# Group-normalised, expert-routed convolution, SiLU, residual, then sign-weight convolution per image

A Trainium2 kernel in raw Bass, and a series of changes to it. Each change is traced through the code, then its result is given.

For each of 16 images the kernel group-normalises, mixes four expert kernels by a routing of the pooled channels, convolves, applies batch norm and SiLU, adds a residual, and normalises again for a convolution with the signs of the second weights. Image 0 is convolved directly in `pd`; later images use row transforms `V` and kernel rows `UM` and `U`, with products in `pb`, `pa` and `pe_`. The tensor engine issues the products, the scalar engine statistics, routing, SiLU and copies, the vector engine mixes and transforms, and the Pool engine the powers. Statistics of up to three images ahead run in `pc` and `ps` while an earlier image is convolved. Every engine follows a fixed program, and semaphores with running counts order the engines against each other.

## The inputs

The reference program's inputs, by name, type and shape:

~~~text
x: float32 [16, 128, 32, 32]
L0_conv_w_route: float32 [4, 128]
L0_conv_b_route: float32 [4]
L0_conv_w_experts: float32 [4, 128, 128, 3, 3]
L0_conv_bn_gamma: float32 [128]
L0_conv_bn_beta: float32 [128]
L0_conv_bn_mean: float32 [128]
L0_conv_bn_var: float32 [128]
L1_conv_W: float32 [128, 128, 3, 3]
~~~

## The kernel

This version passes the check below. Parts that the changes do not touch are left out, as marked.

~~~python
from contextlib import ExitStack
import numpy as np
import concourse.bass as bass
from concourse import mybir
F32 = mybir.dt.float32
F16 = mybir.dt.float16
I32 = mybir.dt.int32
ALU = mybir.AluOpType
ACT = mybir.ActivationFunctionType
B, C, H, W = 16, 128, 32, 32
E, K = 4, 3
HW = H * W
GSIZE = 4
PH = H + 2
KCO = K * C
BANK = 512
GN_EPS = 1e-5
BN_EPS = 1e-5
ACT_SCALE = 256.0
TILES, TROWS = H // 4, 4
POINTS = 6
M1, M2, P1, P2, P0, PINF = range(POINTS)
INVERSE_SCALE = -1.0 / 6.0
K_ZERO, K_INF = -1.5, -6.0
P1_SUM = 6.0
G0, G2, G1 = 0, 1, 2
KX_ORDER = (1, 0, 2)
KX_PLACE = {kx: n for n, kx in enumerate(KX_ORDER)}
DIRECT_PARTS = ((G1, 0, 1), (G1, 1, 3), (G0, 0, 3), (G2, 0, 3))
SLOT_ROW = {G0: 0, G1: 1, G2: 2}
TAP_ORDER = (4, 3, 5, 1, 0, 2, 7, 6, 8)
MID, IN = 0, 1
LAG = 3
CHAINS = B + LAG
LATE = 1
LAST_TILES = 6
LAST_ROWS = LAST_TILES * TROWS
LAST_REST = H - LAST_ROWS + 1
LAST_SCALE = 64.0
RING = 3
QUARTERS = 4
WARM = (40, 8, 15, 26)
FIRST_MIX = tuple((p, x) for p in range(4) for x in (1, 2, 3))
P_GAMMA, P_BETA, P_MEAN, P_VAR, P_WROUTE, P_BROUTE, P_COLS = 0, 1, 2, 3, 4, 8, 12
def build(nc, x, w_experts, w_sign, params, out):
# ... lines 46 to 49 left out
    with ExitStack() as ctx:
        def sb(name, shape, dt=F32):
            return ctx.enter_context(nc.sbuf_tensor(name, shape, dt))
        def psum(name, shape):
            return ctx.enter_context(nc.psum_tensor(name, shape, F32))
        def sem(name):
            return ctx.enter_context(nc.semaphore(name))
        X = sb("X", [C, B, PH, W])
        we = sb("we", [C, K, K, E, C])
        U = [sb(f"U{p}", [C, K, KCO]) for p in range(RING)]
        UM = [sb(f"UM{p}", [C, 4, KCO]) for p in range(2)]
# ... lines 61 to 64 left out
        V = [sb(f"V{p}", [C, TILES, POINTS, W]) for p in range(2)]
# ... lines 66 to 220 left out
        ND = 1
        DVE_RESIDUAL = (0, B - 1)
        def img(i):
            return X[:, i, 1:1 + H, :].rearrange("p h w -> p (h w)")
        def quarter(q):
            n = HW // QUARTERS
            return img(0)[:, q * n:(q + 1) * n]
        def flat(ap):
            return ap.rearrange("p a b -> p (a b)")
        def flat3(ap):
            return ap.rearrange("p t k w -> p (t k w)")
        def wait(eng, s, n):
            if n > 0:
                eng.wait_ge(s, n)
        def rank(t):
            return max(t - ND, 0)
        def mixes_before(t):
            return len(DIRECT_PARTS) * (E - 1) * min(t, ND) + (E - 1) * rank(t)
        def firsts_before(t):
            return len(DIRECT_PARTS) * min(t, ND) + rank(t)
        def kernel_part(u, part):
            slot, a, b = DIRECT_PARTS[part]
            return u[:, slot, a * C:b * C].rearrange("p (k n) -> p k n", k=b - a)
        def expert_part(e, part):
            slot, a, b = DIRECT_PARTS[part]
            return we[:, slot, a:b, e, :]
        def expert(e):
            return we[:].rearrange("p g k e n -> p (g k) e n")[:, :, e, :]
        def nine(u):
            return u[:].rearrange("p g (k n) -> p (g k) n", k=K)
        def tap_weights(row, kx):
            return row[:, KX_PLACE[kx] * C:(KX_PLACE[kx] + 1) * C]
        def direct_bank(i):
            return (pc, pd)[i + 2 - ND]
        def cols(c):
            return (IN if c < LAG else MID), (2 if c < B else 1)
        def small_bank(c):
            return pc[:, c - 1, :] if c in (1, 2) else ps[:]
        def in_one(c):
            return LAG <= c < CHAINS - 1
        def nm(c, k):
            return stats[:, c, k:k + 1]
        def spread(c, k):
            return stats[:, c, 3 - k:4 - k]
        def gstats(c, a, b, step=1):
            return small_bank(c)[:, 256 + 4 * c + a:256 + 4 * c + b:step]
        def gnm(c, k):
            return gstats(c, k, k + 1)
        def gvar(c, k):
            return gstats(c, 3 - k, 4 - k)
        def gnm_chain(c):
            return c + 1 if c < LAG else LAG + 1
        def logits(c):
            return flat3(pa[:])[:, 0:E] if c == 0 else small_bank(c)[:, 128 + E * c:128 + E * (c + 1)]
        def dma_added_before(i):
            return sum(1 for j in range(i % 2, i, 2) if j not in DVE_RESIDUAL)
        def h_before(i):
            return sum(1 for j in DVE_RESIDUAL if j < i)
# ... lines 279 to 285 left out
        def silus(i):
            return i + 1 + (i == B - 1)
        def his(i):
            return i + 2
        def plane(part, i):
            return part[i % 2][:, 0:HW].rearrange("p (h w) -> p h w", w=W)
        def last_points(part):
            n = LAST_TILES * POINTS * W
            return part[(B - 1) % 2][:, 0:n].rearrange("p (t k w) -> p t k w", k=POINTS, w=W)
# ... lines 295 to 297 left out
        def columns_to(c):
            return sum(cols(k)[1] - cols(k)[0] for k in range(1, c + 1))
        def mixed_to(part, x):
            return FIRST_MIX.index((part, x)) + 1
        def reach(k, first, last, size):
            return max(first, 1 - k), min(last, size + 1 - k)
# ... lines 304 to 306 left out
            def load(i):
                sp.dma_start(img(i), x_v[i, :, :]).then_inc(x_loaded[i], 16)
# ... lines 309 to 335 left out
        def _(pool):
# ... lines 337 to 363 left out
            g.tensor_tensor(bn_rs[:], bn_ve[:], nhalf[:, 0:1], ALU.pow).then_inc(bn_rs_ready, 1)
            for c in range(LAG):
                power(c)
            for t in range(ND):
                if t not in DVE_RESIDUAL:
                    residual(t)
            for t in range(1, B + 1):
                power(t + LAG - 1)
                if 0 <= t - 2 < B - LATE:
                    add_output(t - 2)
                if ND <= t < B and t not in DVE_RESIDUAL:
                    residual(t)
        @block.tensor
        def _(pe):
            mm_ = nc.tensor.matmul
            def warm(products):
                for n in range(products):
                    mm_(pd[:, 0, 0:C], ones16[:], ones16[:], start=True, stop=True)
            def first_group_mean():
                pe.wait_ge(agg_ready, 1)
                mm_(gnm(0, IN), gneg[:], agg[0][:, 0:1], start=True, stop=True).then_inc(gnm_ready, 1)
            def wait_bank(c):
                if c > 2:
                    wait(pe, nbias_mid_ready, c - LAG)
                    pe.wait_ge(nbias_in_ready, 1)
                    pe.wait_ge(centre_ready, 2 * (min(c, B) - 1))
                    pe.wait_ge(dev_ready, min(c, B) - 1)
                    pe.wait_ge(th_ready, min(c, B))
            def group_mean(c):
                k = cols(c)[0]
                if k == IN:
                    pe.wait_ge(nm_in_ready, c + 1)
                else:
                    pe.wait_ge(nm_mid_ready, c - LAG + 1)
                wait_bank(c)
                mm_(gnm(c, k), gmat[:], nm(c, k), start=True, stop=True).then_inc(gnm_ready, 1)
            def group_var(c):
                k = cols(c)[0]
                if c == 0:
                    pe.wait_ge(first_spread_ready, 1)
                else:
                    pe.wait_ge(spread_ready, columns_to(c))
                    if c < LAG:
                        pe.wait_ge(centre_ready, 2 * c)
                data = first_spread_col[:] if c == 0 else spread(c, k)
                mm_(gvar(c, k), gmat[:], data, start=True, stop=True).then_inc(gvar_ready, 1)
            def group_stats(c):
                if c < B:
                    pe.wait_ge(nm_in_ready, c + 1)
                pe.wait_ge(nm_mid_ready, c - LAG + 1)
                pe.wait_ge(spread_ready, columns_to(c))
                wait_bank(c)
                step = 1 if c < B else 3
                mm_(gstats(c, 0, 4, step), gmat[:], stats[:, c, 0:4:step], start=True, stop=True).then_inc(gvar_ready, 1)
            def route_logits(i):
                pe.wait_ge(pooled_ready, i + 1)
                mm_(logits(i), ones[:], pooled[:, i, :], start=True, stop=True).then_inc(logits_ready, 1)
            def direct_part(i, part, half, some=slice(None)):
                slot, a, b = DIRECT_PARTS[part]
                taps = KX_ORDER[a:b]
                ky = SLOT_ROW[slot]
                last = part == len(DIRECT_PARTS) - 1
                if half == 0:
                    pe.wait_ge(xn_top_ready, 1)
                else:
                    pe.wait_ge(xn_ready, 1)
                pe.wait_ge(mixed, mixed_to(part, E - 1))
                r0, r1 = reach(ky, half * (H // 2), (half + 1) * (H // 2), H)
                rows = direct_bank(i)[:, half, :].rearrange("p (h w) -> p h w", w=W)
                for kx in taps[some]:
                    c0, c1 = reach(kx, 0, W, W)
                    mm = mm_(rows[:, r0 - half * (H // 2):r1 - half * (H // 2), c0:c1],
                             tap_weights(U[i % RING][:, slot, :], kx),
                             xn[:, r0 + ky:r1 + ky, c0 + kx - 1:c1 + kx - 1],
                             start=(part == 0), stop=(last and kx == taps[-1]))
                if last and kx == taps[-1]:
                    mm.then_inc(direct_ready, 1)
            def point(t, bank, j, k, weights):
                for n, kx in enumerate(KX_ORDER):
                    c0, c1 = reach(kx, 0, W, W)
                    mm = mm_(bank[:, :, j, c0:c1], tap_weights(weights, kx),
                             V[t % 2][:, :, k, c0 + kx - 1:c1 + kx - 1], start=(n == 0), stop=(n == K - 1))
                return mm
            def minus_points(t):
                r = rank(t)
                pe.wait_ge(v_ready, 5 * r + 2)
                wait(pe, minus_ready, r)
                for j, k in enumerate((M1, M2)):
                    pe.wait_ge(kernel_ready, 4 * r + k + 1)
                    mm = point(t, pb, j, k, UM[t % 2][:, k, :])
                mm.then_inc(m_ready, 1)
            def plus_point(t, j):
                r = rank(t)
                k = (P1, P2)[j]
                pe.wait_ge(v_ready, 5 * r + 4)
                wait(pe, sums_ready, 2 * r)
                pe.wait_ge(kernel_ready, 4 * r + k + 1)
                mm = point(t, pa, j, k, UM[t % 2][:, k, :])
                if j == 1:
                    mm.then_inc(m_ready, 1)
            def end_points(t):
                r = rank(t)
                pe.wait_ge(v_ready, 5 * r + 5)
                wait(pe, y_ready, 4 * r)
                for j, (k, slot) in enumerate(((P0, G0), (PINF, G2))):
                    mm = point(t, pe_, j, k, U[t % RING][:, slot, :])
                mm.then_inc(m_ready, 1)
            def product(i, part, tap, first, last):
                ky, kx = tap // K, tap % K
                r0, r1 = reach(ky, first // W, last // W, H)
                c0, c1 = reach(kx, 0, W, W)
                rows = pc[:, first // BANK, 0:last - first].rearrange("p (h w) -> p h w", w=W)
                mm = mm_(rows[:, r0 - first // W:r1 - first // W, c0:c1], ws[:, tap * C:(tap + 1) * C],
                         plane((hi, lo)[part], i)[:, r0 + ky - 1:r1 + ky - 1, c0 + kx - 1:c1 + kx - 1],
                         start=(part == 0 and tap == TAP_ORDER[0]), stop=(part == 1 and tap == TAP_ORDER[-1]))
                if part == 1 and tap == TAP_ORDER[-1]:
                    mm.then_inc(conv_ready, 1)
            def sign_half(i, part, half, taps=TAP_ORDER):
                if part == 0:
                    pe.wait_ge(hi_ready, 1 if i == half == 0 else his(i))
                    if half == 0:
                        wait(pe, evacuated, min(i, B - LATE))
                else:
                    pe.wait_ge(lo_ready, i + 1)
                for tap in taps:
                    product(i, part, tap, half * BANK, (half + 1) * BANK)
            def last_pair(part, n):
                r = rank(B)
                bank, points = ((pb, (M1, M2)), (pa, (P1, P2)), (pe_, (P0, PINF)))[n]
                if part == 0:
                    pe.wait_ge(last_hi_ready, n + 1)
# ... lines 495 to 501 left out
                else:
                    pe.wait_ge(last_lo_ready, n + 1)
                for j, k in enumerate(points):
                    weights = ws[:, (k - P0) * 2 * KCO:((k - P0) * 2 + 1) * KCO] if k >= P0 else wpoint[:, k, :]
                    for m, kx in enumerate(KX_ORDER):
                        c0, c1 = reach(kx, 0, W, W)
                        mm = mm_(bank[:, 0:LAST_TILES, j, c0:c1], weights[:, kx * C:(kx + 1) * C],
                                 last_points((hi, lo)[part])[:, :, k, c0 + kx - 1:c1 + kx - 1],
                                 start=(part == j == m == 0), stop=(part == j == 1 and m == K - 1))
                if part == 1:
                    mm.then_inc(last_m_ready, 1)
            def last_residual():
                pe.wait_ge(silu_ready, 1)
# ... lines 515 to 517 left out
            def last_direct(part):
                (pe.wait_ge(last_hi_ready, 4) if part == 0 else pe.wait_ge(last_lo_ready, 4))
                rows = pd[:, 0, 0:(H - LAST_ROWS) * W].rearrange("p (h w) -> p h w", w=W)
                for tap in TAP_ORDER:
                    ky, kx = tap // K, tap % K
                    r0, r1 = reach(ky, LAST_ROWS, H, H)
                    c0, c1 = reach(kx, 0, W, W)
                    first = r0 + ky - 1 - (LAST_ROWS - 1)
                    mm = mm_(rows[:, r0 - LAST_ROWS:r1 - LAST_ROWS, c0:c1], ws[:, tap * C:(tap + 1) * C],
                             last_rest((hi, lo)[part])[:, first:first + r1 - r0, c0 + kx - 1:c1 + kx - 1],
                             start=False, stop=(part == 1 and tap == TAP_ORDER[-1]))
                if part == 1:
                    mm.then_inc(last_m_ready, 1)
            def sign_conv_last():
                for n in range(2):
                    last_pair(0, n)
                    last_pair(1, n)
                last_direct(0)
                last_direct(1)
                last_pair(0, 2)
                last_pair(1, 2)
            pe.wait_ge(zeroed, 2)
            warm(WARM[0])
            pe.wait_ge(zeroed, 3)
            pe.wait_ge(gmat_ready, 2)
            first_group_mean()
            warm(WARM[1])
            group_var(0)
            warm(WARM[2])
            route_logits(0)
            warm(WARM[3])
            direct_part(0, 0, 0)
            direct_part(0, 0, 1)
            direct_part(0, 1, 0, slice(0, 1))
            group_mean(1)
            direct_part(0, 1, 0, slice(1, 2))
            group_var(1)
            direct_part(0, 1, 1)
            direct_part(0, 2, 0, slice(0, 1))
            route_logits(1)
            group_mean(2)
            direct_part(0, 2, 0, slice(1, 3))
            direct_part(0, 2, 1, slice(0, 1))
            group_var(2)
            direct_part(0, 2, 1, slice(1, 3))
            direct_part(0, 3, 0, slice(0, 2))
            route_logits(2)
            direct_part(0, 3, 0, slice(2, 3))
            direct_part(0, 3, 1)
            for t in range(1, B + 1):
                c = t + LAG - 1
                if t < B:
                    minus_points(t)
                    if t > 1:
                        group_stats(c)
                        sign_half(t - 2, 1, 1, TAP_ORDER[-1:])
                    plus_point(t, 0)
                    if t == 1:
                        group_stats(c)
                    plus_point(t, 1)
                    end_points(t)
                if t == 1:
                    pe.wait_ge(ws_ready, 1)
                if t == B:
                    sign_conv_last()
                elif t == B - 1:
                    sign_half(t - 1, 0, 0)
                    sign_half(t - 1, 0, 1, TAP_ORDER[:5])
                    group_mean(c + 1)
                    sign_half(t - 1, 0, 1, TAP_ORDER[5:])
                    sign_half(t - 1, 1, 0, TAP_ORDER[:5])
                    last_residual()
                    group_var(c + 1)
                    sign_half(t - 1, 1, 0, TAP_ORDER[5:])
                    sign_half(t - 1, 1, 1)
                else:
                    sign_half(t - 1, 0, 0)
                    sign_half(t - 1, 0, 1)
# ... lines 596 to 600 left out
        def _(act):
            activation = nc.scalar.activation
            def mean_in(i):
                act.wait_ge(x_loaded[i], 16)
                wait(act, nm_in_ready, i)
                activation(junk["mean"][:], img(i), ACT.Identity, scale=-1.0 / HW,
                           accum_out=nm(i, IN)).then_inc(nm_in_ready, 1)
            def var_in(i):
                act.wait_ge(nm_in_ready, i + 1)
                wait(act, var_in_ready, i)
                activation(junk["var"][:], img(i), ACT.Square, bias=nm(i, IN),
                           accum_out=var[:, i, IN:IN + 1]).then_inc(var_in_ready, 1)
            def mean_mid(i):
                c = i + LAG
                act.wait_ge(silu_ready, silus(i))
                activation(nm(c, MID), ysum[:, i:i + 1], ACT.Identity, bias=nm(i, IN),
                           scale=-1.0 / HW).then_inc(nm_mid_ready, 1)
            def var_mid(i):
                c = i + LAG
                wait_h(act, i)
                act.wait_ge(nm_mid_ready, i + 1)
                wait(act, var_mid_ready, i)
                activation(junk["mid"][:], img(i), ACT.Square, bias=nm(c, MID),
                           accum_out=var[:, c, MID:MID + 1]).then_inc(var_mid_ready, 1)
# ... lines 625 to 652 left out
            def squares(c):
                a, b = cols(c)
                if not in_one(c):
                    act.wait_ge(gnm_ready, gnm_chain(c))
                if c == CHAINS - 1:
                    act.wait_ge(last_gm_ready, 1)
                if b > IN:
                    act.wait_ge(nm_in_ready, c + 1)
                if a == MID:
                    act.wait_ge(nm_mid_ready, c - LAG + 1)
                if in_one(c):
                    act.wait_ge(base_ready, 1)
                    activation(dev2[:, c, a:b], stats[:, c, a:b], ACT.Square, bias=base[:, 0:1]).then_inc(dev2_ready, 1)
                else:
                    activation(dev2[:, c, a:b], gnm(c, a), ACT.Square, bias=nm(c, a),
                               scale=-1.0).then_inc(dev2_ready, 1)
            def add_variance(c, k):
                act.wait_ge(dev2_ready, c)
                if k == IN:
                    act.wait_ge(var_in_ready, c + 1)
                else:
                    act.wait_ge(var_mid_ready, c - LAG + 1)
                activation(spread(c, k), dev2[:, c, k:k + 1], ACT.Identity, bias=var[:, c, k:k + 1],
                           scale=float(HW)).then_inc(spread_ready, 1)
            def deviation(c):
                if c < B:
                    act.wait_ge(nm_in_ready, c + 1)
                    activation(dev[:, c:c + 1], gnm(c, IN), ACT.Identity, bias=nm(c, IN), scale=-1.0) \
                        .then_inc(dev_ready, 1)
            def deviations(c):
                squares(c)
                deviation(c)
                add_variance(c, IN)
            def variance(c):
                k = cols(c)[0]
                last = c == CHAINS - 1
                act.wait_ge(gvar_ready, c + 1)
                activation(ve[:, c, k:k + 1], gvar(c, k), ACT.Identity, bias=epsilon[:, last:last + 1],
                           scale=1.0 / (HW * (LAST_SCALE if last else ACT_SCALE) ** 2)).then_inc(ve_ready, 1)
            def variances(c):
                a, b = cols(c)
                act.wait_ge(gvar_ready, c + 1)
                activation(gdev2[:, c, a:b], gstats(c, a, b), ACT.Square, bias=base[:, 0:1]).then_inc(gdev2_ready, 1)
                act.wait_ge(gdev2_ready, c - LAG + 1)
                activation(less[:, c, a:b], gdev2[:, c, a:b], ACT.Identity, bias=epsilon[:, 0:1],
                           scale=-1.0 / ACT_SCALE ** 2).then_inc(less_ready, 1)
                act.wait_ge(less_ready, c - LAG + 1)
                for k in range(a, b):
                    op = activation(ve[:, c, k:k + 1], gvar(c, k), ACT.Identity, bias=less[:, c, k:k + 1],
                                    scale=1.0 / (HW * ACT_SCALE ** 2))
                op.then_inc(ve_ready, 1)
            def bias(c, k):
                act.wait_ge(rstd_ready, c + 1)
                activation(nbias[:, c, k:k + 1], gnm(c, k), ACT.Copy,
                           scale=rstd[:, c, k:k + 1]).then_inc((nbias_mid_ready, nbias_in_ready)[k], 1)
            def pooled_plane(i):
                act.wait_ge(dev_ready, i)
                act.wait_ge(rstd_ready, i + 1)
                activation(zr[:, i:i + 1], dev[:, i:i + 1], ACT.Copy, scale=rstd[:, i, IN:IN + 1]) \
                    .then_inc(zr_ready, 1)
            def centring(i):
                if in_one(i):
                    act.wait_ge(gvar_ready, i + 1)
                else:
                    act.wait_ge(gnm_ready, gnm_chain(i))
                for n, factor in enumerate((1.0, P1_SUM)):
                    activation(centre[:, i, n:n + 1], gnm(i, IN), ACT.Copy, scale=-factor).then_inc(centre_ready, 1)
            def pads(i):
                act.wait_ge(centre_ready, 2 * i)
                activation(X[:, i, 0:PH:PH - 1, :], ones[:, 0:2 * W].rearrange("p (a w) -> p a w", a=2), ACT.Copy,
                           scale=centre[:, i, 0:1]).then_inc(pads_ready, 1)
            def normalise_rows(i, first, last):
                act.wait_ge(nbias_in_ready, i + 1)
                activation(xn[:, 1 + first:1 + last, :],
                           img(i).rearrange("p (h w) -> p h w", h=H)[:, first:last, :], ACT.Identity,
                           bias=nbias[:, i, IN:IN + 1], scale=rstd[:, i, IN:IN + 1]).then_inc(xn_ready, 1)
            def routing(i):
                act.wait_ge(logits_ready, i + 1)
                activation(th[:, i, :], logits(i), ACT.Tanh, scale=0.5).then_inc(th_ready, 1)
                act.wait_ge(th_ready, i + 1)
                if i < ND:
                    activation(route[:, i, :], th[:, i, :], ACT.Copy, bias=0.5, scale=0.5).then_inc(route_ready, 1)
                else:
                    act.wait_ge(rstd_ready, i + 1)
                    activation(route[:, i, :], th[:, i, :], ACT.Identity, bias=rstd[:, i, IN:IN + 1],
                               scale=rstd[:, i, IN:IN + 1]).then_inc(route_ready, 1)
            def mix(i):
                act.wait_ge(route_ready, i + 1)
                if i - RING >= ND:
                    act.wait_ge(m_ready, 3 * (rank(i - RING) + 1))
                elif i - RING >= 0:
                    act.wait_ge(direct_ready, 2 * (i - RING + 1))
                for part in range(len(DIRECT_PARTS)):
                    act.wait_ge(we_loaded[part], 16)
                activation(nine(U[i % RING]), expert(0), ACT.Copy,
                           scale=route[:, i, 0:1]).then_inc(mix_first, 1)
            def mix_first_part(i, part):
                act.wait_ge(route_ready, i + 1)
                act.wait_ge(we_loaded[part], 16)
                activation(kernel_part(U[i % RING], part), expert_part(0, part), ACT.Copy,
                           scale=route[:, i, 0:1]).then_inc(mix_first, 1)
            def sign_weights():
                act.wait_ge(ws_loaded, 16)
                activation(ws[:], ws_raw[:], ACT.Sign).then_inc(ws_ready, 1)
            def copy_minus(t):
                r = rank(t)
                act.wait_ge(m_ready, 3 * r + 1)
                wait(act, sums_ready, 2 * r)
                activation(minus[:], flat3(pb[:]), ACT.Copy).then_inc(minus_ready, 1)
            def silu(i):
                if i == 0:
                    act.wait_ge(bn_ready, 5)
                if i < ND:
                    act.wait_ge(direct_ready, 2 * (i + 1))
                    activation(flat3(y[i % 2][:]), flat(direct_bank(i)[:]), ACT.Silu, bias=bn_shift[:, 0:1],
                               scale=bn_direct[:, 0:1], accum_out=ysum[:, i:i + 1]).then_inc(silu_ready, 1)
                elif i < B - 1:
                    act.wait_ge(y_ready, 4 * (rank(i) + 1))
                    activation(flat3(y[i % 2][:]), flat3(y[i % 2][:]), ACT.Silu, bias=bn_shift[:, 0:1],
                               scale=bn_tiles[:, 0:1], accum_out=ysum[:, i:i + 1]).then_inc(silu_ready, 1)
                else:
                    for half in range(2):
                        act.wait_ge(y_ready, 4 * rank(i) + 4 + 2 * half)
                        part = flat3(y[i % 2][:, half * (TILES // 2):(half + 1) * (TILES // 2), :, :])
                        activation(part, part, ACT.Silu, bias=bn_shift[:, 0:1], scale=bn_tiles[:, 0:1],
                                   accum_out=(ysum[:, i:i + 1], last_ysum[:])[half]).then_inc(silu_ready, 1)
            def split_hi(i):
                c = i + LAG
                act.wait_ge(nbias_mid_ready, i + 1)
                if i >= 2:
# ... lines 783 to 787 left out
            def split_hn(i):
                c = i + LAG
                wait(act, lo_ready, i)
                activation(hn[:], img(i), ACT.Identity, bias=nbias[:, c, MID:MID + 1],
                           scale=rstd[:, c, MID:MID + 1]).then_inc(hn_ready, 1)
            def last_hi():
                c = CHAINS - 1
                act.wait_ge(rstd_ready, c + 1)
                act.wait_ge(conv_ready, 2 * (B - 2))
                for n, k in enumerate((M1, P1, P0)):
                    act.wait_ge(last_v_ready, (2, 4, 5)[n])
                    activation(last_points(hi)[:, :, k:k + 2, :], V[0][:, 0:LAST_TILES, k:k + 2, :], ACT.Copy,
# ... lines 800 to 813 left out
            def evacuate(i):
                act.wait_ge(conv_ready, 2 * (i + 1))
                if i >= 2:
                    act.wait_ge(out_added[i % 2], 16 * (i // 2))
                activation(ev[i % 2][:], flat(pc[:]), ACT.Copy, scale=1.0 / ACT_SCALE).then_inc(evacuated, 1)
            for q in (1, 3):
                act.dma_start(quarter(q), x_quarters[0, q, :, :]).then_inc(x_quarter_loaded[q], 16)
            act.wait_ge(zeroed, 1)
            activation(warm_out[:], nhalf[:, 0:1], ACT.Silu)
            act.wait_ge(zeroed, 6)
            bias(0, IN)
            routing(0)
            mix_first_part(0, 0)
            normalise_rows(0, H // 2 + 1, H)
            mix_first_part(0, 1)
            mean_in(1)
            mix_first_part(0, 2)
            var_in(1)
            mix_first_part(0, 3)
            deviations(1)
            centring(1)
            pads(1)
            variance(1)
            mean_in(2)
            pooled_plane(1)
            var_in(2)
            routing(1)
            mix(1)
            deviations(2)
            centring(2)
            pads(2)
            variance(2)
            mean_in(3)
            pooled_plane(2)
            var_in(3)
            routing(2)
            mix(2)
            sign_weights()
            silu(0)
            mean_mid(0)
            squares(LAG)
            add_variance(LAG, IN)
            var_mid(0)
            add_variance(LAG, MID)
            copy_minus(1)
            for t in range(1, B):
                c = t + LAG - 1
                if t > 1:
                    var_mid(t - 1)
                    add_variance(c, MID)
                variances(c)
                if t > 1:
                    copy_minus(t)
                    evacuate(t - 2)
                deviation(c)
                if c < B:
                    centring(c)
                    pads(c)
                bias(c, MID)
                split_hi(t - 1)
                if c < B:
                    pooled_plane(c)
                split_hn(t - 1)
                if t == 1:
# ... lines 878 to 883 left out
                if c + 1 < B:
                    mean_in(c + 1)
                if c + 1 < B:
                    var_in(c + 1)
                if c + 1 < CHAINS - 1:
                    squares(c + 1)
                if c + 1 < B:
                    add_variance(c + 1, IN)
                if c < B:
                    routing(c)
                    mix(c)
            last_mean()
            last_variance()
            variance(CHAINS - 1)
            last_hi()
            evacuate(B - 2)
# ... lines 900 to 902 left out
        def _(dve):
# ... lines 904 to 944 left out
            def first_spread():
                dve.wait_ge(gnm_ready, 1)
                v.tensor_scalar(first_d[:], gnm(0, IN), agg[0][:, 0:1], None, ALU.add) \
                 .then_inc(first_d_ready, 1)
# ... lines 949 to 956 left out
            def first_variance():
                dve.wait_ge(gvar_ready, 1)
                v.tensor_scalar(ve[:, 0, IN:IN + 1], gvar(0, IN), 1.0 / ACT_SCALE ** 2,
                                GN_EPS / ACT_SCALE ** 2, ALU.mult, ALU.add).then_inc(first_ve_ready, 1)
# ... lines 961 to 972 left out
            def pool_routes(c):
                if c < B:
                    dve.wait_ge(zr_ready, c)
                    v.scalar_tensor_tensor(out=pooled[:, c, :], in0=wroute[:], scalar=zr[:, c:c + 1], in1=bshare[:],
                                           op0=ALU.mult, op1=ALU.add).then_inc(pooled_ready, 1)
            def mix_part(part, e):
# ... lines 979 to 983 left out
                v.scalar_tensor_tensor(out=u, in0=expert_part(e, part), scalar=route[:, 0, e:e + 1],
                                       in1=u, op0=ALU.mult, op1=ALU.add).then_inc(mixed, 1)
            def mix(i, e):
                if i < ND or i >= B:
                    return
                if e == 1:
                    dve.wait_ge(mix_first, firsts_before(i) + 1)
                else:
                    dve.wait_ge(mixed, mixes_before(i) + e - 1)
                v.scalar_tensor_tensor(out=nine(U[i % RING]), in0=expert(e), scalar=route[:, i, e:e + 1],
                                       in1=nine(U[i % RING]), op0=ALU.mult, op1=ALU.add).then_inc(mixed, 1)
# ... lines 995 to 1002 left out
            def kernel_rows(i, sign):
# ... lines 1004 to 1008 left out
                v.tensor_tensor(um[:, first, :], even[:, 0, :], u[:, G1, :], ALU.subtract if sign < 0 else ALU.add) \
                 .then_inc(kernel_ready, 1)
                dve.wait_ge(even_ready, 2 * r + 2)
                v.scalar_tensor_tensor(out=um[:, first + 1, :], in0=u[:, G1, :], scalar=2.0 * sign,
                                       in1=even[:, 1, :], op0=ALU.mult, op1=ALU.add).then_inc(kernel_ready, 1)
            def all_rows(i):
                if i < ND or i >= B:
# ... lines 1016 to 1027 left out
            def transform_minus(i):
                if i < ND or i >= B:
                    return
                r, vi = rank(i), V[i % 2]
                dve.wait_ge(e_ready, r + 1)
                v.tensor_tensor(vi[:, :, M1, :], e_rows[:, :, 2, :], e_rows[:, :, 1, :], ALU.subtract) \
                 .then_inc(v_ready, 1)
                dve.wait_ge(f_ready, r + 1)
                v.scalar_tensor_tensor(out=vi[:, :, M2, :], in0=f_rows[:, :, 0, :], scalar=-2.0,
                                       in1=f_rows[:, :, 1, :], op0=ALU.mult, op1=ALU.add).then_inc(v_ready, 1)
            def transform_plus(i):
                if i < ND or i >= B:
                    return
                vi = V[i % 2]
                v.scalar_tensor_tensor(out=vi[:, :, P1, :], in0=e_rows[:, :, 2, :], scalar=centre[:, i, 1:2],
                                       in1=e_rows[:, :, 1, :], op0=ALU.add, op1=ALU.add).then_inc(v_ready, 1)
                v.scalar_tensor_tensor(out=vi[:, :, P2, :], in0=f_rows[:, :, 0, :], scalar=2.0,
                                       in1=f_rows[:, :, 1, :], op0=ALU.mult, op1=ALU.add).then_inc(v_ready, 1)
            def transform_ends(i):
                if i < ND or i >= B:
                    return
                vi = V[i % 2]
                er = e_rows[:].rearrange("p t k w -> p t (k w)")
                v.tensor_tensor(vi[:].rearrange("p t k w -> p t (k w)")[:, :, P0 * W:(PINF + 1) * W],
                                er[:, :, 2 * W:4 * W], er[:, :, 0:2 * W], ALU.subtract).then_inc(v_ready, 1)
            def inverse_sums(t):
                r = rank(t)
                dve.wait_ge(minus_ready, r + 1)
                dve.wait_ge(m_ready, 3 * r + 2)
                v.tensor_tensor(flat3(sums[:]), flat3(pa[:]), minus[:], ALU.add).then_inc(sums_ready, 1)
                v.tensor_tensor(flat3(diffs[:]), flat3(pa[:]), minus[:], ALU.subtract).then_inc(sums_ready, 1)
            def inverse_inner(t):
                r, yt = rank(t), y[t % 2]
                dve.wait_ge(sums_ready, 2 * r + 1)
                v.scalar_tensor_tensor(out=outer[:, :, 0, :], in0=sums[:, :, 1, :], scalar=-0.25, in1=sums[:, :, 0, :],
                                       op0=ALU.mult, op1=ALU.add).then_inc(outer_ready, 1)
                dve.wait_ge(sums_ready, 2 * r + 2)
                v.scalar_tensor_tensor(out=outer[:, :, 1, :], in0=diffs[:, :, 1, :], scalar=-2.0,
                                       in1=diffs[:, :, 0, :], op0=ALU.mult, op1=ALU.add).then_inc(outer_ready, 1)
                if t >= 2:
                    if t - 2 in DVE_RESIDUAL:
                        dve.wait_ge(h_ready, h_before(t - 2) + 1)
                    else:
                        dve.wait_ge(added[t % 2], 16 * (dma_added_before(t - 2) + 1))
                v.scalar_tensor_tensor(out=yt[:, :, 1, :], in0=diffs[:, :, 1, :], scalar=-0.5, in1=diffs[:, :, 0, :],
                                       op0=ALU.mult, op1=ALU.add).then_inc(y_ready, 1)
                v.tensor_tensor(yt[:, :, 2, :], sums[:, :, 0, :], sums[:, :, 1, :], ALU.subtract).then_inc(y_ready, 1)
            def inverse_outer(t):
                r, yt = rank(t), y[t % 2]
                dve.wait_ge(outer_ready, 2 * r + 2)
                dve.wait_ge(m_ready, 3 * r + 3)
                for a, b in ((0, TILES // 2), (TILES // 2, TILES)) if t == B - 1 else ((0, TILES),):
                    for k, row, scale in ((0, 0, K_ZERO), (1, 3, K_INF)):
                        v.scalar_tensor_tensor(out=yt[:, a:b, row, :], in0=pe_[:, a:b, k, :], scalar=scale,
                                               in1=outer[:, a:b, k, :], op0=ALU.mult, op1=ALU.add) \
                         .then_inc(y_ready, 1)
# ... lines 1084 to 1093 left out
            def low_part(i):
                dve.wait_ge(hn_ready, i + 1)
                dve.wait_ge(hi_ready, his(i))
                if i >= 2:
                    dve.wait_ge(conv_ready, 2 * (i - 1))
                v.tensor_tensor(lo[i % 2][:, 0:HW], hn[:], hi[i % 2][:, 0:HW], ALU.subtract).then_inc(lo_ready, 1)
# ... lines 1100 to 1115 left out
            def centre_last():
                i, c = B - 1, CHAINS - 1
                dve.wait_ge(gnm_ready, gnm_chain(c))
                v.tensor_scalar(last_gm[:], gnm(c, MID), 1.0, None, ALU.mult).then_inc(last_gm_ready, 1)
                dve.wait_ge(last_gm_ready, 1)
# ... lines 1121 to 1143 left out
            def last_low_parts():
                c = CHAINS - 1
                dve.wait_ge(rstd_ready, c + 1)
                dve.wait_ge(sign_points_ready, 4)
                for n, k in enumerate((M1, P1, P0)):
                    dve.wait_ge(last_hi_ready, n + 1)
                    dve.wait_ge(last_v_ready, (2, 4, 5)[n])
# ... lines 1151 to 1157 left out
            def last_inverse():
                n, scale = LAST_TILES * 2 * W, INVERSE_SCALE / LAST_SCALE
                dve.wait_ge(last_minus_ready, 1)
                dve.wait_ge(last_m_ready, 2)
                v.tensor_tensor(flat3(sums[:])[:, 0:n], flat3(pa[:])[:, 0:n], minus[:, 0:n], ALU.add) \
                 .then_inc(last_sums_ready, 1)
                v.tensor_tensor(flat3(diffs[:])[:, 0:n], flat3(pa[:])[:, 0:n], minus[:, 0:n], ALU.subtract) \
                 .then_inc(last_sums_ready, 1)
                sm, df, yt = sums[:, 0:LAST_TILES], diffs[:, 0:LAST_TILES], y[0][:, 0:LAST_TILES]
# ... lines 1167 to 1217 left out
            transform_ends(1)
            mix(1, 1)
            mix(1, 2)
            pool_routes(2)
            mix(1, 3)
            even_rows(1)
            kernel_rows(1, -1)
            kernel_rows(1, 1)
            for t in range(1, B):
                if t == B - 1:
                    sign_points()
                all_rows(t + 1)
                if t == 1:
                    residual(0)
                inner_rows(t + 1)
                transform_minus(t + 1)
                transform_plus(t + 1)
                transform_ends(t + 1)
                mix(t + 1, 1)
                inverse_sums(t)
                inverse_inner(t)
                inverse_outer(t)
                pool_routes(t + LAG - 1)
                low_part(t - 1)
                mix(t + 1, 2)
                mix(t + 1, 3)
                even_rows(t + 1)
                kernel_rows(t + 1, -1)
                kernel_rows(t + 1, 1)
            residual_last()
            centre_last()
            last_rows_of_points()
            last_transform()
            last_low_parts()
            last_inverse()
            last_outputs()
def kernel(x, L0_conv_w_route, L0_conv_b_route, L0_conv_w_experts, L0_conv_bn_gamma, L0_conv_bn_beta,
           L0_conv_bn_mean, L0_conv_bn_var, L1_conv_W):
    import concourse.bacc as bacc
    from concourse.bass_utils import run_bass_kernel_spmd
    lay = np.ascontiguousarray
    bn = [np.asarray(a)[:, None] for a in (L0_conv_bn_gamma, L0_conv_bn_beta, L0_conv_bn_mean, L0_conv_bn_var)]
    params = bn + [np.asarray(L0_conv_w_route).T, np.broadcast_to(np.asarray(L0_conv_b_route)[None, :], (C, E))]
    arrays = {
        "x": lay(x),
        "w_experts": lay(np.transpose(np.asarray(L0_conv_w_experts), (2, 3, 4, 0, 1))[:, :, list(KX_ORDER)]),
        "w_sign": lay(np.transpose(np.asarray(L1_conv_W), (1, 2, 3, 0))),
        "params": lay(np.concatenate(params, axis=1)),
    }
    nc = bacc.Bacc("TRN2", target_bir_lowering=False, num_devices=1)
    args = [nc.dram_tensor(n, a.shape, mybir.dt.from_np(a.dtype), kind="ExternalInput").ap() for n, a in arrays.items()]
    out = nc.dram_tensor("out", (B, C, H, W), F32, kind="ExternalOutput").ap()
# ... lines 1270 to 1273 left out
~~~

## The check

Each version is built for the chip and then run in the instruction-level simulator with its race detector on. The run must end, and the outputs must be finite and agree with the reference within bounds. A version can fail by a data race (a PSUM bank conflict among them), a semaphore race, a deadlock, NaN or inf, wrong values, a read of memory that it has not written, or a refusal by the build. The simulator fills memory that was never written with NaN and refuses most reads of bytes that still belong to an earlier tile.

## Change 1, to the kernel above

~~~diff
--- before.py
+++ after.py
@@ -438,11 +438,12 @@
                              start=(part == 0), stop=(last and kx == taps[-1]))
                 if last and kx == taps[-1]:
                     mm.then_inc(direct_ready, 1)
-            def point(t, bank, j, k, weights):
-                for n, kx in enumerate(KX_ORDER):
+            def point(t, bank, j, k, weights, taps=KX_ORDER):
+                for kx in taps:
                     c0, c1 = reach(kx, 0, W, W)
                     mm = mm_(bank[:, :, j, c0:c1], tap_weights(weights, kx),
-                             V[t % 2][:, :, k, c0 + kx - 1:c1 + kx - 1], start=(n == 0), stop=(n == K - 1))
+                             V[t % 2][:, :, k, c0 + kx - 1:c1 + kx - 1], start=(kx == KX_ORDER[0]),
+                             stop=(kx == KX_ORDER[-1]))
                 return mm
             def minus_points(t):
                 r = rank(t)
@@ -452,14 +453,14 @@
                     pe.wait_ge(kernel_ready, 4 * r + k + 1)
                     mm = point(t, pb, j, k, UM[t % 2][:, k, :])
                 mm.then_inc(m_ready, 1)
-            def plus_point(t, j):
+            def plus_point(t, j, taps=KX_ORDER):
                 r = rank(t)
                 k = (P1, P2)[j]
                 pe.wait_ge(v_ready, 5 * r + 4)
                 wait(pe, sums_ready, 2 * r)
                 pe.wait_ge(kernel_ready, 4 * r + k + 1)
-                mm = point(t, pa, j, k, UM[t % 2][:, k, :])
-                if j == 1:
+                mm = point(t, pa, j, k, UM[t % 2][:, k, :], taps)
+                if j == 1 and taps[-1] == KX_ORDER[-1]:
                     mm.then_inc(m_ready, 1)
             def end_points(t):
                 r = rank(t)
@@ -572,9 +573,10 @@
                         group_stats(c)
                         sign_half(t - 2, 1, 1, TAP_ORDER[-1:])
                     plus_point(t, 0)
+                    plus_point(t, 1, KX_ORDER[:1])
                     if t == 1:
                         group_stats(c)
-                    plus_point(t, 1)
+                    plus_point(t, 1, KX_ORDER[1:])
                     end_points(t)
                 if t == 1:
                     pe.wait_ge(ws_ready, 1)
@@ -829,11 +831,11 @@
             mean_in(1)
             mix_first_part(0, 2)
             var_in(1)
-            mix_first_part(0, 3)
             deviations(1)
             centring(1)
+            mix_first_part(0, 3)
+            variance(1)
             pads(1)
-            variance(1)
             mean_in(2)
             pooled_plane(1)
             var_in(2)
@@ -841,8 +843,8 @@
             mix(1)
             deviations(2)
             centring(2)
+            variance(2)
             pads(2)
-            variance(2)
             mean_in(3)
             pooled_plane(2)
             var_in(3)
~~~

The change splits the second `plus_point` around `group_stats(3)` at t == 1 by adding a `taps` argument, and reorders `mix_first_part(0, 3)`, `variance` and `pads` on the scalar engine. Two things are to be checked: whether the split accumulation in `pa` starts once and raises `m_ready` once, and whether `deviations(1)` and `centring(1)` can meet their waits before `mix_first_part(0, 3)` is issued.

`KX_ORDER` is `(1, 0, 2)`, so `KX_ORDER[:1]` holds kx = 1 and `KX_ORDER[1:]` holds 0 and 2. `point` sets `start` only at kx = 1, which covers all 32 columns, and `stop` only at kx = 2. The three j = 0 products stand ahead of both calls. Between the calls at t == 1, `group_stats(3)` writes `small_bank(3)`, which is `ps`, not `pa`. The raise needs `taps[-1] == KX_ORDER[-1]`: 1 fails, 2 holds. Each P2 sum starts once and `m_ready` gains one from the pair, three per image.

`squares(1)` and `centring(1)` wait for `gnm_ready` 2, raised by `group_mean(1)`. That stands behind parts 0 and 1 only, so `mixed_to(1, 3)` = 6 is its largest mix count; part 3 supplies counts 10 to 12. It also needs `nm_in_ready` 2 from `mean_in(1)`, and `add_variance(1, IN)` needs `var_in_ready` 2 from `var_in(1)`. Both calls are ahead on the scalar engine. `group_var(1)` then finds `spread_ready` 1 and `centre_ready` 2 raised ahead of `variance(1)`, and `group_var(2)` finds 2 and 4 ahead of `variance(2)`.

Verdict: it passes the check.

Result: the version passed the check.

## Change 2, to the kernel above

~~~diff
--- before.py
+++ after.py
@@ -452,15 +452,14 @@
                     pe.wait_ge(kernel_ready, 4 * r + k + 1)
                     mm = point(t, pb, j, k, UM[t % 2][:, k, :])
                 mm.then_inc(m_ready, 1)
-            def plus_point(t, j):
+            def plus_points(t):
                 r = rank(t)
-                k = (P1, P2)[j]
                 pe.wait_ge(v_ready, 5 * r + 4)
                 wait(pe, sums_ready, 2 * r)
-                pe.wait_ge(kernel_ready, 4 * r + k + 1)
-                mm = point(t, pa, j, k, UM[t % 2][:, k, :])
-                if j == 1:
-                    mm.then_inc(m_ready, 1)
+                for j, k in enumerate((P1, P2)):
+                    pe.wait_ge(kernel_ready, 4 * r + k + 1)
+                    mm = point(t, pa, j, k, UM[t % 2][:, k, :])
+                mm.then_inc(m_ready, 1)
             def end_points(t):
                 r = rank(t)
                 pe.wait_ge(v_ready, 5 * r + 5)
@@ -551,19 +550,20 @@
             direct_part(0, 1, 0, slice(0, 1))
             group_mean(1)
             direct_part(0, 1, 0, slice(1, 2))
+            direct_part(0, 1, 1, slice(0, 1))
             group_var(1)
-            direct_part(0, 1, 1)
+            direct_part(0, 1, 1, slice(1, 2))
             direct_part(0, 2, 0, slice(0, 1))
             route_logits(1)
+            direct_part(0, 2, 0, slice(1, 3))
             group_mean(2)
-            direct_part(0, 2, 0, slice(1, 3))
-            direct_part(0, 2, 1, slice(0, 1))
+            direct_part(0, 2, 1)
+            direct_part(0, 3, 0, slice(0, 1))
             group_var(2)
-            direct_part(0, 2, 1, slice(1, 3))
-            direct_part(0, 3, 0, slice(0, 2))
+            direct_part(0, 3, 0, slice(1, 3))
+            direct_part(0, 3, 1, slice(0, 1))
             route_logits(2)
-            direct_part(0, 3, 0, slice(2, 3))
-            direct_part(0, 3, 1)
+            direct_part(0, 3, 1, slice(1, 3))
             for t in range(1, B + 1):
                 c = t + LAG - 1
                 if t < B:
@@ -571,10 +571,9 @@
                     if t > 1:
                         group_stats(c)
                         sign_half(t - 2, 1, 1, TAP_ORDER[-1:])
-                    plus_point(t, 0)
+                    plus_points(t)
                     if t == 1:
                         group_stats(c)
-                    plus_point(t, 1)
                     end_points(t)
                 if t == 1:
                     pe.wait_ge(ws_ready, 1)
@@ -829,21 +828,21 @@
             mean_in(1)
             mix_first_part(0, 2)
             var_in(1)
-            mix_first_part(0, 3)
             deviations(1)
             centring(1)
+            mix_first_part(0, 3)
             pads(1)
             variance(1)
+            pooled_plane(1)
             mean_in(2)
-            pooled_plane(1)
-            var_in(2)
             routing(1)
             mix(1)
+            var_in(2)
             deviations(2)
             centring(2)
+            mean_in(3)
             pads(2)
             variance(2)
-            mean_in(3)
             pooled_plane(2)
             var_in(3)
             routing(2)
@@ -853,6 +852,7 @@
             mean_mid(0)
             squares(LAG)
             add_variance(LAG, IN)
+            sign_weights()
             var_mid(0)
             add_variance(LAG, MID)
             copy_minus(1)
@@ -1233,10 +1233,13 @@
                 transform_minus(t + 1)
                 transform_plus(t + 1)
                 transform_ends(t + 1)
-                mix(t + 1, 1)
+                if t > 1:
+                    mix(t + 1, 1)
                 inverse_sums(t)
                 inverse_inner(t)
                 inverse_outer(t)
+                if t == 1:
+                    mix(t + 1, 1)
                 pool_routes(t + LAG - 1)
                 low_part(t - 1)
                 mix(t + 1, 2)
~~~

The change merges the plus points, reorders the opening work on three engines, and adds a `sign_weights()` call after `add_variance(LAG, IN)`. Two things are to be checked: whether every write of `ws` is ordered against the other writes and the reads of it, and whether `group_var(2)`, now behind a part-3 product, and `variance(2)` can both meet their waits in the new orders.

Both `sign_weights()` calls store the signs of the same `ws_raw` from the scalar engine; `ws_ready` goes to 1, then 2. The first `product` comes in `sign_half(0, 0, 0)`, behind `group_stats(3)`, which waits for `spread_ready` `columns_to(3)` = 1 + 1 + 2 = 4. The fourth raise is `add_variance(LAG, MID)`, which follows the second call and waits for `var_mid(0)`, also behind it. The Trainium skill, page "PSUM — Partial Sum Buffer", makes ScalarE's queue a strict FIFO. So the raise of `silu_ready` by `silu(0)`, for which `mean_mid(0)` waits between the two calls, covers the first store ahead of the second, and the fourth raise of `spread_ready` covers both, so both precede every product.

`group_var(2)` stands behind a part-3 product that needs `mixed` 12. Its fourth `mix_first` raise, `mix_first_part(0, 3)`, is issued before `pads(1)`. `group_mean(2)` needs `nm_in_ready` 3 from `mean_in(2)`. `route_logits(1)` ahead of it needs `pooled_plane(1)`, behind `variance(1)`, whose `gvar_ready` 2 follows from `deviations(1)` and `centring(1)`. `deviations(2)` and `centring(2)` then raise `spread_ready` to 2 and `centre_ready` to 4 ahead of `variance(2)`, which gets `gvar_ready` 3. None of these waits looks to work that stands behind it.

Verdict: it passes the check.

Result: the version passed the check.

## Change 3, to the kernel above

~~~diff
--- before.py
+++ after.py
@@ -848,7 +848,6 @@
             var_in(3)
             routing(2)
             mix(2)
-            sign_weights()
             silu(0)
             mean_mid(0)
             squares(LAG)
~~~

The change removes the `sign_weights()` call that stands between `mix(2)` and `silu(0)` on the scalar engine. Two things are to be checked: whether `ws_ready` still reaches the 1 that the tensor engine waits for at t == 1, and whether `ws` holds the signs of `ws_raw` before `product` reads it.

`ws_ready` is raised by `activation(ws[:], ws_raw[:], ACT.Sign).then_inc(ws_ready, 1)` inside `sign_weights`, and the removed line was the call to that function. At t == 1 the tensor engine issues `minus_points(1)`, both plus points, `group_stats(3)` and `end_points(1)`, then meets `pe.wait_ge(ws_ready, 1)` with the count at 0. No raise is left, so it stays there.

The same activation is the write of `ws` that `product` depends on, so the products would also read memory never written. That second fault is not reached, because every `sign_half` stands behind the wait on the same engine.

The rest stops in turn. `route_logits` has run for images 0, 1 and 2, so `logits_ready` is 3. The scalar engine passes `variances(3)`, fed by `group_stats(3)`, and parks in `routing(3)`, which needs 4. `mix(3)` is behind it, so `mix_first` stays at 4 + 1 + 1 = 6, and the vector engine's `mix(3, 1)` needs `firsts_before(3) + 1` = 7. The kernel deadlocks.

Verdict: it deadlocks.

Result: the version deadlocked.

~~~text
DeadlockException: Deadlock detected!
simulate(): machine quiescent with 8 timeline(s) still parked — deadlock:
  Core 0: PE is stuck at I-438 (EventSemaphore, just before kernel.py:476): ws_ready (Sem135) is 0 and must be >= 1. Nothing found on this core adds to it.
  Core 0: DVE is stuck at I-2942 (TensorScalarPtr, kernel.py:992): mix_first (Sem167) is 6 and must be >= 7. ACT I-1891 (Activation, kernel.py:747) would add 1, but comes 6 instructions after I-1881, where ACT is stuck; 12 more instructions would add to it.
  Core 0: ACT is stuck at I-1881 (Activation, kernel.py:731): logits_ready (Sem156) is 3 and must be >= 4. PE I-459 (Matmult, kernel.py:420) would add 1, but comes 19 instructions after I-438, where PE is stuck; 12 more instructions would add to it.
[cut]
~~~

## Change 4, on top of change 2

~~~diff
--- before.py
+++ after.py
@@ -403,8 +403,6 @@
                     pe.wait_ge(first_spread_ready, 1)
                 else:
                     pe.wait_ge(spread_ready, columns_to(c))
-                    if c < LAG:
-                        pe.wait_ge(centre_ready, 2 * c)
                 data = first_spread_col[:] if c == 0 else spread(c, k)
                 mm_(gvar(c, k), gmat[:], data, start=True, stop=True).then_inc(gvar_ready, 1)
             def group_stats(c):
@@ -547,15 +545,14 @@
             warm(WARM[3])
             direct_part(0, 0, 0)
             direct_part(0, 0, 1)
-            direct_part(0, 1, 0, slice(0, 1))
+            direct_part(0, 1, 0)
             group_mean(1)
-            direct_part(0, 1, 0, slice(1, 2))
             direct_part(0, 1, 1, slice(0, 1))
             group_var(1)
             direct_part(0, 1, 1, slice(1, 2))
-            direct_part(0, 2, 0, slice(0, 1))
+            direct_part(0, 2, 0, slice(0, 2))
             route_logits(1)
-            direct_part(0, 2, 0, slice(1, 3))
+            direct_part(0, 2, 0, slice(2, 3))
             group_mean(2)
             direct_part(0, 2, 1)
             direct_part(0, 3, 0, slice(0, 1))
@@ -710,10 +707,7 @@
                 activation(zr[:, i:i + 1], dev[:, i:i + 1], ACT.Copy, scale=rstd[:, i, IN:IN + 1]) \
                     .then_inc(zr_ready, 1)
             def centring(i):
-                if in_one(i):
-                    act.wait_ge(gvar_ready, i + 1)
-                else:
-                    act.wait_ge(gnm_ready, gnm_chain(i))
+                act.wait_ge(gvar_ready, i + 1)
                 for n, factor in enumerate((1.0, P1_SUM)):
                     activation(centre[:, i, n:n + 1], gnm(i, IN), ACT.Copy, scale=-factor).then_inc(centre_ready, 1)
             def pads(i):
@@ -829,21 +823,21 @@
             mix_first_part(0, 2)
             var_in(1)
             deviations(1)
+            mix_first_part(0, 3)
+            variance(1)
             centring(1)
-            mix_first_part(0, 3)
+            pooled_plane(1)
             pads(1)
-            variance(1)
-            pooled_plane(1)
             mean_in(2)
             routing(1)
             mix(1)
             var_in(2)
             deviations(2)
+            mean_in(3)
+            variance(2)
             centring(2)
-            mean_in(3)
+            pooled_plane(2)
             pads(2)
-            variance(2)
-            pooled_plane(2)
             var_in(3)
             routing(2)
             mix(2)
~~~

The change drops the `centre_ready` wait from `group_var`, makes `centring` always wait on `gvar_ready`, and moves `centring` behind `variance` for images 1 and 2. Two things are to be checked: whether `squares` and `deviation` finish reading `gnm(c, IN)` before `group_var(c)` writes that bank of `pc`, and whether `centring(c)` finishes reading it before `route_logits(c)` writes there.

For c = 1 and 2, `columns_to(c)` is c, and `group_var(c)` still waits for that `spread_ready` count, raised by `add_variance(c, IN)`. Inside `deviations` the order is `squares(c)`, `deviation(c)`, `add_variance(c, IN)`, and the last waits for `dev2_ready` c, raised by `squares(c)`. The Trainium skill, page "PSUM — Partial Sum Buffer", gives ScalarE a strict FIFO queue, so `deviation(c)` is also done when that count arrives. Both reads of `gnm(c, IN)` precede the write.

`centring(c)` now reads after the write: `gvar_ready` c + 1 is the raise of `group_var(c)`. That product writes column 256 + 4c + 2, while `gnm(c, IN)` is column 256 + 4c + 1; by the same page a starting matmul clears bits, not data, so the mean survives. `route_logits(c)` waits for `pooled_ready` c + 1. That comes from `pool_routes(c)`, which waits for `zr_ready` c from `pooled_plane(c)`, issued behind `centring(c)` on the scalar FIFO. The two reads are therefore finished first. `variance(c)` needs only `group_var(c)`, which no longer waits for `centring(c)`, so no circle forms.

Verdict: it passes the check.

Result: the version passed the check.

## Change 5, on top of change 1

~~~diff
--- before.py
+++ after.py
@@ -459,8 +459,8 @@
                 pe.wait_ge(v_ready, 5 * r + 4)
                 wait(pe, sums_ready, 2 * r)
                 pe.wait_ge(kernel_ready, 4 * r + k + 1)
-                mm = point(t, pa, j, k, UM[t % 2][:, k, :], taps)
-                if j == 1 and taps[-1] == KX_ORDER[-1]:
+                mm = point(t, pa, j, k, UM[t % 2][:, k, :])
+                if j == 1:
                     mm.then_inc(m_ready, 1)
             def end_points(t):
                 r = rank(t)
@@ -832,9 +832,9 @@
             mix_first_part(0, 2)
             var_in(1)
             deviations(1)
-            centring(1)
             mix_first_part(0, 3)
             variance(1)
+            centring(1)
             pads(1)
             mean_in(2)
             pooled_plane(1)
~~~

The change makes `plus_point` call `point` without `taps` and raise `m_ready` whenever j == 1, and moves `centring(1)` behind `variance(1)`. Two things are to be checked: whether `m_ready` advances by the three per image that its waiters count, and whether `variance(1)` can get its `gvar_ready` from `group_var(1)` before `centring(1)` raises `centre_ready`.

`plus_point(t, 1, KX_ORDER[:1])` and `plus_point(t, 1, KX_ORDER[1:])` are both still called for every t below `B`. Each now issues all three products and, with j == 1, raises `m_ready`. With `minus_points` and `end_points` that makes 1 + 2 + 1 = 4 per image, while the waiters count 3. `inverse_sums(1)` would be let through at 2 while the second call writes `pa` again. This is a fault, but `plus_point` is first called in the loop at t == 1, behind all of the opening work, where `group_var(1)` stands.

On the scalar engine `deviations(1)` raises `spread_ready` to 1, and `mix_first_part(0, 3)` follows. `variance(1)` then waits for `gvar_ready` 2; `group_var(0)` has raised 1. The second raise belongs to `group_var(1)`, which, since 1 < `LAG`, also executes `pe.wait_ge(centre_ready, 2 * c)`, a wait for 2. `centre_ready` is 0, and its two raises are in `centring(1)`, directly behind `variance(1)`. The tensor engine waits for `centring(1)`, which is held by `variance(1)`, which waits for the tensor engine: a deadlock.

Verdict: it deadlocks.

Result: the version deadlocked.

~~~text
DeadlockException: Deadlock detected!
simulate(): machine quiescent with 17 timeline(s) still parked — deadlock:
  Core 0: PE waits for ACT, ACT waits for PE.
  Core 0: PE is stuck at I-363 (Matmult, kernel.py:409): centre_ready (Sem164) is 0 and must be >= 2. ACT I-1850 (Activation, kernel.py:721) would add 1, but comes 1 instruction after I-1848, where ACT is stuck; 29 more instructions would add t
~~~
